# A change to a kernel

A Trainium2 kernel in raw Bass. Each change is traced through the code before it is run; then its result is given, and at the end why.

## The inputs

From the reference program:

~~~python
kernel_name = 'mk_adj_preln_d1_adj_1024_567e30'
_drawn_inputs = setup_inputs
def setup_inputs(seed: int = 0):
    np.random.seed(seed)
    _w = jnp.asarray
    def _rec_inputs():
        import jax
        import jax.numpy as jnp
        _gk = jax.random.key(seed)
        x = -0.0003929 + 0.9999 * jax.random.normal(jax.random.fold_in(_gk, 1), (32, 512, 1024), jnp.float32)
        _a = jax.random.bernoulli(jax.random.fold_in(_gk, 2), 0.0625, (512, 512))
        _a = jnp.logical_or(_a, jnp.swapaxes(_a, -1, -2))
        _a = jnp.logical_or(_a, jnp.eye(512, dtype=bool))
        _af = _a.astype(jnp.float32)
        _af = _af * jax.random.uniform(jax.random.fold_in(_gk, 3), (512, 512), jnp.float32, 0.05, 0.198159)
        adj = _af
        return x, adj
    x, adj = _rec_inputs()
    def _L0_gnn_setup():
        import jax, jax.numpy as jnp
        import numpy as np
        NEG_SLOPE = 0.01
        key = jax.random.key(seed)
        k1, k2, k3, k4, k5 = jax.random.split(key, 5)
        B, C, N, O = (32, 512, 1024, 512)
        x = jax.random.normal(k1, (B, C, N), dtype=jnp.float32)
        wq = jax.random.normal(k2, (C,), dtype=jnp.float32) * (1.0 / np.sqrt(C))
        wk = jax.random.normal(k3, (C,), dtype=jnp.float32) * (1.0 / np.sqrt(C))
        wm = jax.random.normal(k4, (O, C), dtype=jnp.float32) * (1.0 / np.sqrt(C))
        bm = jax.random.normal(k5, (O,), dtype=jnp.float32) * 0.01
        return {'x': x, 'wq': wq, 'wk': wk, 'wm': wm, 'bm': bm}
    _L0_gnn_all = _L0_gnn_setup()
    _L0_gnn_in = {k: v for k, v in _L0_gnn_all.items() if k in ('wq', 'wk', 'bm', )}
    del _L0_gnn_all
    return {
        "x": x,
        "adj": adj,
        "L0_gnn_wq": _L0_gnn_in["wq"],
        "L0_gnn_wk": _L0_gnn_in["wk"],
        "L0_gnn_bm": _L0_gnn_in["bm"],
    }
def setup_inputs(seed=0):
    import zlib
    import numpy as np
    out = dict(_drawn_inputs(seed))
    spreads = {}
    factors = {'L0_gnn_wq': 8.0, 'L0_gnn_wk': 8.0, 'L0_gnn_bm': 8.0}
    for name, (base, spread) in spreads.items():
        noise = np.random.default_rng([zlib.crc32(name.encode()), seed]).standard_normal(out[name].shape)
        drawn = base * np.exp(spread * noise) if base else spread * noise
        out[name] = jnp.asarray(drawn.astype(out[name].dtype))
    for name, factor in factors.items():
        out[name] = (out[name] * factor).astype(out[name].dtype)
    return out
~~~

## The kernel

This version passes the check below. Lines that stand in the diff are not repeated here, as marked.

~~~python
import concourse.bass as bass
from concourse import mybir
from contextlib import ExitStack
def preln_graph_attention_kernel(
    nc: bass.Bass,
    x: bass.AP,
    adj: bass.AP,
    wq: bass.AP,
    wk: bass.AP,
    bm: bass.AP,
    out: bass.AP,
):
    f32, f16, bf16, u32 = mybir.dt.float32, mybir.dt.float16, mybir.dt.bfloat16, mybir.dt.uint32
    ALU = mybir.AluOpType
    ACT = mybir.ActivationFunctionType
    AX = mybir.AxisListType
    NB, C, N = x.shape
    O = adj.shape[0]
    P = 128
    CT, OT, NT = C // P, O // P, N // P
    MH = 512
    HALVES = N // MH
    GROUPS = HALVES * OT
    XS = 3
    OB = 4
    WC = O + 2
    WB = WC // 2
    EPS = 1e-5
    SLOPE = 0.01
    ATT_SCALE = 2.0 ** 15
    Z_CAP = 80.0
    MIN_SCALE = 2.0 ** -120
    EXPONENT_BITS = 0x7F800000
    q_dram = nc.dram_tensor("q_row", [N], f32).ap()
    ab_dram = nc.dram_tensor("ab_rows", [2, N], f32).ap()
    ctx = ExitStack()
    with ctx:
        def sb(name, shape, dt):
            return ctx.enter_context(nc.sbuf_tensor(name, shape, dt))
        def sem(name):
            return ctx.enter_context(nc.semaphore(name))
# ... lines 42 to 59 stand in the diff
        rs1 = sb("rs1", [P, CT], f32)
# ... lines 61 to 67 stand in the diff
        e_col = sb("e_col", [P, 2, NT], f32)
        den = sb("den", [P, NT], f32)
        rden = sb("rden", [P, NT], f32)
        ab_col = sb("ab_col", [P, 2, NT], f32)
# ... lines 72 to 78 stand in the diff
        at = 2 * OT * C + 2 * C
        ident = prep[:, at:at + P]
        qk_w = prep[:, at + P:at + P + 2 * CT].rearrange("p (j c) -> p j c", j=2)
        qk_ws = prep[:, at + P + 8:at + P + 8 + 2 * CT].rearrange("p (j c) -> p j c", j=2)
        amax = prep[:, at + P + 16:at + P + 22]
# ... lines 84 to 94 stand in the diff
        s_wT = sem("adj_transposed")
        s_whi = sem("w_hi_ready")
        s_w_ready = sem("w_ready")
        s_stats = sem("stats_ready")
        s_mv = sem("mean_var_ready")
        s_rs = sem("rstd_step")
        s_rstd = sem("rstd_ready")
        s_xn = sem("xn_ready")
        s_hhi = sem("h_hi_ready")
        s_h = sem("h_ready")
        s_ydone = sem("y_done")
        s_yhi = sem("y_hi_ready")
        s_y = sem("y_ready")
        s_qk = sem("qk_ready")
        s_qout = sem("q_in_dram")
        s_qbc = sem("q_spread")
        s_qmax = sem("qmax_step")
        s_z = sem("z_step")
        s_e = sem("e_ready")
        s_den = sem("den_ready")
        s_rden = sem("rden_ready")
        s_ab = sem("ab_ready")
        s_about = sem("ab_in_dram")
        s_abbc = sem("ab_spread")
        s_a = sem("att_a_ready")
        s_af = sem("att_f_ready")
# ... lines 121 to 166 stand in the diff
                    sp.dma_start(ab_dram.rearrange("j (p t) -> p j t", t=NT), ab_col[:, :, :]).then_inc(s_about, 16)
                    sp.wait_ge(s_about, (s + 2) * 16)
# ... lines 169 to 181 stand in the diff
        @block.gpsimd
# ... lines 183 to 313 stand in the diff
            step.then_inc(s_prep, 1)
            dve.wait_ge(s_prep, 1)
            nc.vector.tensor_scalar(amax_g, amax, MIN_SCALE, None, ALU.max).then_inc(s_prep, 1)
            dve.wait_ge(s_prep, 2)
            nc.vector.tensor_scalar(pow2.bitcast(u32), amax_g.bitcast(u32), EXPONENT_BITS, None,
                                    ALU.bitwise_and).then_inc(s_prep, 1)
            dve.wait_ge(s_prep, 3)
            nc.vector.reciprocal(inv2, pow2).then_inc(s_prep, 1)
            nc.vector.tensor_scalar(out_scale[:, :], pow2[:, 0:OT], 1.0 / ATT_SCALE, None, ALU.mult)
            nc.vector.tensor_copy(qk_scale[:, :], pow2[:, OT:OT + 2])
            dve.wait_ge(s_prep, 4)
            for o in range(OT):
                nc.vector.tensor_scalar(adj_s[:, o, :], adj_f[:, o, :], inv2[:, o:o + 1], None, ALU.mult)
            for j in range(2):
                step = nc.vector.tensor_scalar(qk_ws[:, j, :], qk_w[:, j, :], inv2[:, OT + j:OT + j + 1], None,
# ... lines 329 to 446 stand in the diff
            pe.wait_ge(s_ident, 2)
            pe.wait_ge(s_prep, 5)
            for c in range(CT):
# ... lines 450 to 487 stand in the diff
def kernel(**inputs):
    import numpy as _np
    import concourse.bacc as _bacc
    from concourse import mybir as _mybir
    from concourse.bass_utils import run_bass_kernel_spmd as _run
    nc = _bacc.Bacc("TRN2", target_bir_lowering=False, num_devices=1)
    arrays, args = {}, []
    for name in _INS:
        a = _np.ascontiguousarray(inputs[name])
        arrays[f"in_{name}_dram"] = a
        args.append(nc.dram_tensor(f"in_{name}_dram", a.shape, _mybir.dt.from_np(a.dtype), kind="ExternalInput").ap())
    shape = _np.shape(inputs['x'])
    args.append(nc.dram_tensor("out_0_dram", shape, _mybir.dt.float32, kind="ExternalOutput").ap())
    preln_graph_attention_kernel(nc, *args)
    r = _run(nc, [arrays], core_ids=[0])
    return r.results[0]["out_0_dram"]
~~~

## The check

Each version is built for the chip and then run in the instruction-level simulator with its race detector on. The run must end, and the outputs must be finite and agree with the reference within bounds. A version can fail by a data race, a semaphore race, a deadlock, NaN or inf, wrong values, a read of memory that it has not written, or a refusal by the build. The simulator fills memory that was never written with NaN and refuses most reads of bytes that still belong to an earlier tile.

## Change 1, to the kernel above

~~~diff
--- before.py
+++ after.py
@@ -42,18 +42,18 @@
         x_sb = sb("x_sb", [P, XS, CT, N], f32)
         h_sb = sb("h_sb", [P, 2, CT, N], f16)
         y_sb = sb("y_sb", [P, 2, 2, NT, WC], f16)
-        att_sb = sb("att_sb", [P, 2, HALVES, 2, NT, MH], f16)
+        att_sb = sb("att_sb", [P, 2, 2, NT, N], f16)
         w_sb = sb("w_sb", [P, 2, CT, WC], f16)
         rows = sb("rows", [P, 2, N], f32)
         xn = sb("xn", [P, 2, N], f32)
-        att_a = sb("att_a", [P, 2, MH], f32)
-        att_f = sb("att_f", [P, 2, MH], f32)
-        relu_out = sb("relu_out", [P, 2, MH], f32)
+        att_a = sb("att_a", [P, 2, N], f32)
+        att_f = sb("att_f", [P, 2, N], f32)
         unused = sb("unused", [P, 2, N], bf16)
         stats = sb("stats", [P, CT, 2, 6], f32)
         mean_var = sb("mean_var", [P, CT, 2], f32)
         var_eps = sb("var_eps", [P, CT], f32)
         minus_half = sb("minus_half", [P, CT], f32)
+        minus_one = sb("minus_one", [P, CT], f32)
         three_halves = sb("three_halves", [P, CT], f32)
         eps = sb("eps", [P, CT], f32)
         rs0 = sb("rs0", [P, CT], f32)
@@ -61,7 +61,8 @@
         rs2 = sb("rs2", [P, CT], f32)
         rs3 = sb("rs3", [P, CT], f32)
         rstd = sb("rstd", [P, CT], f32)
-        qk_col = sb("qk_col", [P, 2, NT], f32)
+        shift = sb("shift", [P, CT], f32)
+        qk_col = sb("qk_col", [P, 2, 2, NT], f32)
         qmax = sb("qmax", [P, 3], f32)
         z_col = sb("z_col", [P, 2, NT], f32)
         r_col = sb("r_col", [P, NT], f32)
@@ -72,7 +73,7 @@
         bias = sb("bias", [P, OT], f32)
         out_scale = sb("out_scale", [P, OT], f32)
         qk_scale = sb("qk_scale", [P, 2], f32)
-        prep = att_sb[:, :, :, :, :, :].rearrange("p a b c d e -> p (a b c d e)").bitcast(f32)
+        prep = att_sb[:, 0, :, :, :].rearrange("p a t m -> p (a t m)").bitcast(f32)
         adj_f = prep[:, 0:OT * C].rearrange("p (o c) -> p o c", o=OT)
         adj_s = prep[:, OT * C:2 * OT * C].rearrange("p (o c) -> p o c", o=OT)
         qk_all = prep[:, 2 * OT * C:2 * OT * C + 2 * C].rearrange("p (j c) -> p j c", j=2)
@@ -84,11 +85,13 @@
         amax_g = prep[:, at + P + 24:at + P + 30]
         pow2 = prep[:, at + P + 32:at + P + 38]
         inv2 = prep[:, at + P + 40:at + P + 46]
+        h_one = att_sb[:, 1, :, 0:CT, :]
         psY = ctx.enter_context(nc.psum_tensor("psY", [P, 2, 2, 512], f32))
         psO = ctx.enter_context(nc.psum_tensor("psO", [P, OB, MH], f32))
         x_loaded = [[sem(f"x_loaded{o}_{p}") for p in range(2)] for o in range(CT)]
         x_stored = [sem(f"x_stored{o}") for o in range(OT)]
-        s_w = sem("weights_loaded")
+        s_adj = [sem(f"adj_loaded{o}") for o in range(OT)]
+        s_w = sem("vectors_loaded")
         s_prep = sem("prep_step")
         s_ident = sem("ident_ready")
         s_const = sem("const_ready")
@@ -121,46 +124,58 @@
         s_ahi = sem("att_hi_ready")
         s_att = sem("att_ready")
         s_odone = sem("out_done")
-        s_relu = sem("out_bank_free")
-        s_added = sem("relu_out_free")
+        s_relu = sem("relu_ready")
+        s_added = sem("residual_added")
         block = ctx.enter_context(nc.Block())
         def slots(eng, slot):
-            slot(-1, 1)
-            with eng.Fori(0, (NB - 2) // 2) as i:
+            for s in (-1, 0, 1):
+                slot(s, s % 2)
+            with eng.Fori(0, (NB - 4) // 2) as i:
                 for par in range(2):
-                    slot(eng.snap(2 * i + par), par)
-            slot(NB - 2, 0)
-            slot(NB - 1, 1)
-        def last(s):
+                    slot(eng.snap(2 * i + (2 + par)), par)
+            for s in (NB - 2, NB - 1):
+                slot(s, s % 2)
+        def ahead(s):
             return NB - 1 - s if isinstance(s, int) else 2
-        def x_tile(eng, b, o, lo=0, hi=N):
+        def is_slot(s, *which):
+            return isinstance(s, int) and s in which
+        def tiles_before(b):
+            return 0 if is_slot(b, 0, 1) else NT // 2
+        def x_tile(b, o, lo=0, hi=N):
             if isinstance(b, int):
                 return x_sb[:, b % XS, o, lo:hi]
             return x_sb[:, bass.ds(b, 1), o, lo:hi]
         def x_slot(eng, b):
             return b if isinstance(b, int) else eng.snap(b % XS)
+        def h_of(b):
+            return h_one if is_slot(b, 1) else h_sb
+        def flat(b, ap):
+            return ap if isinstance(b, int) else ap.rearrange("p (a n) -> p a n", a=1)
         @block.sync
         def _(sp):
-            sp.dma_start(adj_f, adj.rearrange("(t p) c -> p t c", p=P)).then_inc(s_w, 16)
-            for j, w in enumerate((wq, wk)):
-                sp.dma_start(qk_all[:, j, :], w.rearrange("(a c) -> a c", a=1).broadcast_to([P, C])).then_inc(s_w, 16)
-            def load_x(b, par, need_store):
+            for o in range(OT):
+                sp.dma_start(adj_f[:, o, :], adj[o * P:(o + 1) * P, :]).then_inc(s_adj[o], 16)
+            def load_x(b, par, stored):
+                xs = x_slot(sp, b)
                 for o in range(CT):
-                    if need_store is not None:
-                        sp.wait_ge(x_stored[o], need_store)
+                    if not is_slot(b, 0, 1, 2):
+                        sp.wait_ge(x_stored[o], stored)
                     src = x[b, o * P:(o + 1) * P, :] if isinstance(b, int) else \
                         x[bass.ds(b, 1), o * P:(o + 1) * P, :].rearrange("b p n -> p b n")
-                    sp.dma_start(x_tile(sp, x_slot(sp, b), o), src).then_inc(x_loaded[o][par], 16)
-            load_x(0, 0, None)
-            load_x(1, 1, None)
+                    sp.dma_start(x_tile(xs, o), src).then_inc(x_loaded[o][par], 16)
+            load_x(0, 0, 0)
+            load_x(1, 1, 0)
             def slot(s, par):
-                if last(s) >= 2 and not (isinstance(s, int) and s < 0):
+                xs = None if is_slot(s, -1) else x_slot(sp, s)
+                att_made = (s + 1) * NT if isinstance(s, int) else sp.snap((s + 1) * NT)
+                if ahead(s) >= 2 and not is_slot(s, -1):
                     load_x(s + 2, par, s * 16)
-                if last(s) >= 1:
+                if ahead(s) >= 1:
                     sp.wait_ge(s_qk, s + 2)
-                    sp.dma_start(q_dram.rearrange("(p t) -> p t", t=NT), qk_col[:, 0, :]).then_inc(s_qout, 16)
+                    sp.dma_start(q_dram.rearrange("(p t) -> p t", t=NT), qk_col[:, 1 - par, 0, :]).then_inc(s_qout, 16)
                     sp.wait_ge(s_qout, (s + 2) * 16)
-                    sp.wait_ge(s_att, (s + 1) * 2 * NT)
+                    if not is_slot(s, -1):
+                        sp.wait_ge(s_att, att_made)
                     sp.dma_start(rows[:, 0, :], q_dram.rearrange("(a n) -> a n", a=1).broadcast_to([P, N]))\
                       .then_inc(s_qbc, 16)
                     sp.wait_ge(s_ab, s + 2)
@@ -169,13 +184,12 @@
                     sp.dma_start(rows[:, :, :],
                                  ab_dram.rearrange("(a j) n -> a j n", a=1).broadcast_to([P, 2, N]))\
                       .then_inc(s_abbc, 16)
-                if not (isinstance(s, int) and s < 0):
-                    xs = x_slot(sp, s)
+                if not is_slot(s, -1):
                     for o in range(OT):
-                        sp.wait_ge(s_added, s * GROUPS + (2 + GROUPS - OT + o + 1))
+                        sp.wait_ge(s_added, s * GROUPS + (CT + GROUPS - OT + o + 1))
                         dst = out[s, o * P:(o + 1) * P, :] if isinstance(s, int) else \
                             out[bass.ds(s, 1), o * P:(o + 1) * P, :].rearrange("b p n -> p b n")
-                        sp.dma_start(dst, x_tile(sp, xs, o)).then_inc(x_stored[o], 16)
+                        sp.dma_start(dst, x_tile(xs, o)).then_inc(x_stored[o], 16)
             slots(sp, slot)
             for o in range(OT):
                 sp.wait_ge(x_stored[o], 16 * NB)
@@ -183,131 +197,176 @@
         def _(pool):
             nc.gpsimd.memset(ident, 0.0).then_inc(s_ident, 1)
             nc.gpsimd.memset(minus_half[:, :], -0.5)
+            nc.gpsimd.memset(minus_one[:, :], -1.0)
             nc.gpsimd.memset(three_halves[:, :], 1.5)
             nc.gpsimd.memset(eps[:, :], EPS).then_inc(s_const, 1)
-            nc.gpsimd.memset(relu_out[:, 0, :], 0.0).then_inc(s_added, 1)
-            nc.gpsimd.memset(relu_out[:, 1, :], 0.0).then_inc(s_added, 1)
             pool.wait_ge(s_ident, 1)
             nc.gpsimd.affine_select(out=ident, in_=ident, compare_op=ALU.not_equal, fill=1.0, base=0,
                                     pattern=[[-1, P]], channel_multiplier=1).then_inc(s_ident, 1)
             pool.wait_ge(s_const, 1)
             def inverse_root(b):
+                STEPS = 8
                 pool.wait_ge(s_mv, b + 1)
                 nc.gpsimd.tensor_tensor(var_eps[:, :], mean_var[:, :, 1], eps[:, :], ALU.add).then_inc(s_rs, 1)
-                pool.wait_ge(s_rs, b * 6 + 1)
+                pool.wait_ge(s_rs, b * STEPS + 1)
                 nc.gpsimd.tensor_tensor(rs0[:, :], var_eps[:, :], minus_half[:, :], ALU.pow).then_inc(s_rs, 1)
-                pool.wait_ge(s_rs, b * 6 + 2)
+                pool.wait_ge(s_rs, b * STEPS + 2)
                 nc.gpsimd.tensor_tensor(rs1[:, :], var_eps[:, :], rs0[:, :], ALU.mult).then_inc(s_rs, 1)
-                pool.wait_ge(s_rs, b * 6 + 3)
+                pool.wait_ge(s_rs, b * STEPS + 3)
                 nc.gpsimd.tensor_tensor(rs2[:, :], rs1[:, :], rs0[:, :], ALU.mult).then_inc(s_rs, 1)
-                pool.wait_ge(s_rs, b * 6 + 4)
+                pool.wait_ge(s_rs, b * STEPS + 4)
                 nc.gpsimd.tensor_tensor(rs3[:, :], rs2[:, :], minus_half[:, :], ALU.mult).then_inc(s_rs, 1)
-                pool.wait_ge(s_rs, b * 6 + 5)
+                pool.wait_ge(s_rs, b * STEPS + 5)
                 nc.gpsimd.tensor_tensor(rs1[:, :], rs3[:, :], three_halves[:, :], ALU.add).then_inc(s_rs, 1)
-                pool.wait_ge(s_rs, b * 6 + 6)
-                nc.gpsimd.tensor_tensor(rstd[:, :], rs1[:, :], rs0[:, :], ALU.mult).then_inc(s_rstd, 1)
+                pool.wait_ge(s_rs, b * STEPS + 6)
+                nc.gpsimd.tensor_tensor(rstd[:, :], rs1[:, :], rs0[:, :], ALU.mult).then_inc(s_rs, 1)
+                pool.wait_ge(s_rs, b * STEPS + 7)
+                nc.gpsimd.tensor_tensor(rs3[:, :], mean_var[:, :, 0], rstd[:, :], ALU.mult).then_inc(s_rs, 1)
+                pool.wait_ge(s_rs, b * STEPS + 8)
+                nc.gpsimd.tensor_tensor(shift[:, :], rs3[:, :], minus_one[:, :], ALU.mult).then_inc(s_rstd, 1)
             inverse_root(0)
             def slot(s, par):
-                if last(s) >= 2:
+                if ahead(s) >= 2:
                     inverse_root(s + 2)
-                if isinstance(s, int) and s < 0:
-                    return
-                xs = x_slot(pool, s)
-                for g in range(GROUPS):
-                    half, o = divmod(g, OT)
-                    pool.wait_ge(s_relu, s * GROUPS + (CT + g + 1))
-                    xt = x_tile(pool, xs, o, half * MH, (half + 1) * MH)
-                    nc.gpsimd.tensor_tensor(xt, xt, relu_out[:, g % 2, :], ALU.add).then_inc(s_added, 1)
             slots(pool, slot)
         @block.scalar
         def _(act):
-            act.dma_start(bias[:, :], bm.rearrange("(t p) -> p t", p=P), allow_slow_non_contiguous=True).then_inc(s_w, 16)
+            for j, w in enumerate((wq, wk)):
+                act.dma_start(qk_all[:, j, :], w.rearrange("(a c) -> a c", a=1).broadcast_to([P, C])).then_inc(s_w, 16)
             for j, w in enumerate((wq, wk)):
                 act.dma_start(qk_w[:, j, :], w.rearrange("(t p) -> p t", p=P), allow_slow_non_contiguous=True)\
                    .then_inc(s_w, 16)
+            act.dma_start(bias[:, :], bm.rearrange("(t p) -> p t", p=P), allow_slow_non_contiguous=True)\
+               .then_inc(s_w, 16)
             for c in range(CT):
-                act.wait_ge(s_wT, c + 1)
+                act.wait_ge(s_wT, CT)
                 nc.scalar.activation(w_sb[:, 0, c, 0:O], psO[:, c, :], ACT.Copy).then_inc(s_whi, 1)
-            def h_hi(b, o):
-                act.wait_ge(s_xn, b * CT + (o + 1))
-                nc.scalar.activation(h_sb[:, 0, o, :], xn[:, o % 2, :], ACT.Relu).then_inc(s_hhi, 1)
-            def exps(b):
+            def h_hi(b, o, xs):
+                if o == 0:
+                    act.wait_ge(s_rstd, b + 1)
+                if not is_slot(b, 0, 1):
+                    act.wait_ge(s_h, b * CT + (o - 1))
+                    nc.scalar.activation(flat(b, xn[:, o % 2, :]), x_tile(xs, o), ACT.Identity,
+                                         bias=shift[:, o:o + 1], scale=rstd[:, o:o + 1]).then_inc(s_xn, 1)
+                nc.scalar.activation(flat(b, h_of(b)[:, 0, o, :]), x_tile(xs, o), ACT.Relu,
+                                     bias=shift[:, o:o + 1], scale=rstd[:, o:o + 1]).then_inc(s_hhi, 1)
+            def exps(b, par):
+                q = qk_col[:, par, 0, :]
                 act.wait_ge(s_z, b * 2 + 2)
+                nc.scalar.activation(rows[:, 1, :], rows[:, 0, :], ACT.Exp, bias=qmax[:, 2:3], scale=SLOPE)
                 nc.scalar.activation(r_col[:, :], z_col[:, 1, :], ACT.Exp)
-                nc.scalar.activation(e_col[:, 0, :], qk_col[:, 0, :], ACT.Exp, bias=qmax[:, 1:2])
-                nc.scalar.activation(e_col[:, 1, :], qk_col[:, 0, :], ACT.Exp, bias=qmax[:, 2:3], scale=SLOPE)
-                nc.scalar.activation(rows[:, 1, :], rows[:, 0, :], ACT.Exp, bias=qmax[:, 2:3], scale=SLOPE)
                 nc.scalar.activation(rows[:, 0, :], rows[:, 0, :], ACT.Exp, bias=qmax[:, 1:2]).then_inc(s_e, 1)
-            def a_part(b, half, t):
-                i = half * NT + t
-                if isinstance(b, int) and b == 0 and i < 2:
-                    pass
-                else:
-                    act.wait_ge(s_af, b * 2 * NT + (i - 1))
+                nc.scalar.activation(e_col[:, 0, :], q, ACT.Exp, bias=qmax[:, 1:2])
+                nc.scalar.activation(e_col[:, 1, :], q, ACT.Exp, bias=qmax[:, 2:3], scale=SLOPE).then_inc(s_e, 1)
+            def att_a_part(b, par, t):
                 if t == 0:
                     act.wait_ge(s_abbc, b * 16 + 16)
-                nc.scalar.activation(att_a[:, i % 2, :], rows[:, 0, half * MH:(half + 1) * MH], ACT.Copy,
+                if not (is_slot(b, 0) and t < 2):
+                    act.wait_ge(s_af, b * NT + (t - 1))
+                nc.scalar.activation(att_a[:, t % 2, :], rows[:, 0, :], ACT.Copy,
                                      scale=e_col[:, 0, t:t + 1]).then_inc(s_a, 1)
-            def att_hi(b, par, half, t):
-                i = half * NT + t
-                act.wait_ge(s_af, b * 2 * NT + (i + 1))
-                nc.scalar.activation(att_sb[:, par, half, 0, t, :], att_f[:, i % 2, :], ACT.Copy)\
-                  .then_inc(s_ahi, 1)
+            def att_hi(b, par, t):
+                act.wait_ge(s_af, b * NT + (t + 1))
+                nc.scalar.activation(att_sb[:, par, 0, t, :], att_f[:, t % 2, :], ACT.Copy).then_inc(s_ahi, 1)
+            def att_steps(b, par, lo, hi):
+                for t in range(lo, hi, 2):
+                    for step in (att_a_part, att_hi):
+                        for u in (t, t + 1):
+                            step(b, par, u)
+                            yield
             def y_hi(b, par, t):
                 act.wait_ge(s_ydone, b * NT + (t + 1))
                 nc.scalar.activation(y_sb[:, par, 0, t, :].rearrange("p (j c) -> p j c", j=2),
                                      psY[:, t % 2, :, 0:WB], ACT.Copy).then_inc(s_yhi, 1)
             def relu(s, g):
                 act.wait_ge(s_odone, s * GROUPS + (g + 1))
-                act.wait_ge(s_added, s * GROUPS + (g + 1))
-                nc.scalar.activation(relu_out[:, g % 2, :], psO[:, g % OB, :], ACT.Relu,
+                nc.scalar.activation(psO[:, g % OB, :], psO[:, g % OB, :], ACT.Relu,
                                      bias=bias[:, g % OT:g % OT + 1],
                                      scale=out_scale[:, g % OT:g % OT + 1]).then_inc(s_relu, 1)
             for o in range(CT):
-                h_hi(0, o)
+                h_hi(0, o, 0)
             def slot(s, par):
-                first = isinstance(s, int) and s < 0
-                for t in range(0, NT, 2):
-                    if not first:
-                        a_part(s, 1, t)
-                        a_part(s, 1, t + 1)
-                        att_hi(s, par, 1, t)
-                    if last(s) >= 1:
-                        y_hi(s + 1, 1 - par, t)
-                    if not first:
-                        att_hi(s, par, 1, t + 1)
-                    if last(s) >= 1:
-                        y_hi(s + 1, 1 - par, t + 1)
-                if last(s) >= 1:
-                    exps(s + 1)
-                if not first:
-                    for g in range(3):
+                if is_slot(s, -1):
+                    for t in range(NT):
+                        y_hi(0, 0, t)
+                        if t >= 4:
+                            h_hi(1, t - 4, 1)
+                    return
+                steps = att_steps(s, par, tiles_before(s), NT)
+                for t in range(NT if ahead(s) >= 1 else 0):
+                    if is_slot(s, 0) and t == 2:
+                        exps(0, 0)
+                    if not is_slot(s, 0):
+                        next(steps, None)
+                        if tiles_before(s) == 0:
+                            next(steps, None)
+                    y_hi(s + 1, 1 - par, t)
+                for _ in steps:
+                    pass
+                xs = x_slot(act, s + 2) if ahead(s) >= 2 else None
+                relu(s, 0)
+                if is_slot(s, 0):
+                    for g in (1, 2, 3):
                         relu(s, g)
-                if last(s) >= 2:
                     for o in range(CT):
-                        h_hi(s + 2, o)
-                if not first:
-                    for g in range(3, 5):
-                        relu(s, g)
-                if last(s) >= 1:
-                    for t in range(0, NT, 2):
-                        a_part(s + 1, 0, t)
-                        a_part(s + 1, 0, t + 1)
-                        att_hi(s + 1, 1 - par, 0, t)
-                        att_hi(s + 1, 1 - par, 0, t + 1)
-                        if t == 4 and not first:
-                            relu(s, 5)
-                elif not first:
+                        h_hi(2, o, xs)
+                    relu(s, 4)
+                    exps(1, 1)
+                else:
+                    if ahead(s) >= 1:
+                        exps(s + 1, 1 - par)
+                    relu(s, 1)
+                    if ahead(s) >= 2:
+                        h_hi(s + 2, 0, xs)
+                        h_hi(s + 2, 1, xs)
+                    relu(s, 2)
+                    if ahead(s) >= 2:
+                        h_hi(s + 2, 2, xs)
+                        h_hi(s + 2, 3, xs)
+                    relu(s, 3)
+                    relu(s, 4)
+                if ahead(s) >= 1:
+                    steps = att_steps(s + 1, 1 - par, 0, tiles_before(s + 1))
+                    for _ in range(4):
+                        next(steps, None)
                     relu(s, 5)
-                if not first:
-                    relu(s, 6)
-                    relu(s, 7)
+                    for _ in steps:
+                        pass
+                else:
+                    relu(s, 5)
+                relu(s, 6)
+                relu(s, 7)
             slots(act, slot)
         @block.vector
         def _(dve):
-            dve.wait_ge(s_w, 16 * 6)
+            def layer_stats(b, par, o, xs):
+                dve.wait_ge(x_loaded[o][par], b * 8 + (16 - 8 * par))
+                for j in range(2):
+                    step = nc.vector.bn_stats(stats[:, o, j, :], x_tile(xs, o, j * 512, (j + 1) * 512))
+                if o < CT - 1:
+                    return
+                step.then_inc(s_stats, 1)
+                dve.wait_ge(s_stats, b + 1)
+                dve.nop(nofuse=True)
+                for o in range(CT):
+                    step = nc.vector.bn_aggr(mean_var[:, o, :], stats[:, o, :, :].rearrange("p a b -> p (a b)"))
+                step.then_inc(s_mv, 1)
+            def layer_norm(b, o):
+                if o == 0:
+                    dve.wait_ge(s_rstd, b + 1)
+                if not (b == 0 and o < 2):
+                    dve.wait_ge(s_h, b * CT + (o - 1))
+                nc.vector.tensor_scalar(xn[:, o % 2, :], x_tile(b, o), mean_var[:, o, 0:1], rstd[:, o:o + 1],
+                                        ALU.subtract, ALU.mult).then_inc(s_xn, 1)
+            def h_lo(b, o):
+                dve.wait_ge(s_xn, b * CT + (o + 1))
+                dve.wait_ge(s_hhi, b * CT + (o + 1))
+                nc.vector.scalar_tensor_tensor(h_of(b)[:, 1, o, :], xn[:, o % 2, :], 0.0,
+                                               h_of(b)[:, 0, o, :], ALU.max, ALU.subtract).then_inc(s_h, 1)
             for o in range(OT):
+                dve.wait_ge(s_adj[o], 16)
                 nc.vector.reduce_max(amax[:, o:o + 1], adj_f[:, o, :], AX.X, apply_absolute_value=True)
+            dve.wait_ge(s_w, 16 * 5)
             for j in range(2):
                 step = nc.vector.reduce_max(amax[:, OT + j:OT + j + 1], qk_all[:, j, :], AX.X,
                                             apply_absolute_value=True)
@@ -329,118 +388,156 @@
                                                ALU.mult)
             step.then_inc(s_prep, 1)
             dve.wait_ge(s_prep, 5)
-            nc.vector.tensor_copy(w_sb[:, 0, :, O:WC].rearrange("p c j -> p j c"), qk_ws).then_inc(s_prep, 1)
+            w_vec = [w_sb[:, i, :, O:WC].rearrange("p c j -> p j c") for i in range(2)]
+            nc.vector.tensor_copy(w_vec[0], qk_ws).then_inc(s_prep, 1)
+            layer_stats(0, 0, 0, 0)
             dve.wait_ge(s_prep, 6)
-            nc.vector.tensor_tensor(w_sb[:, 1, :, O:WC].rearrange("p c j -> p j c"), qk_ws,
-                                    w_sb[:, 0, :, O:WC].rearrange("p c j -> p j c"), ALU.subtract)
+            nc.vector.tensor_tensor(w_vec[1], qk_ws, w_vec[0], ALU.subtract)
+            for o in range(1, CT):
+                layer_stats(0, 0, o, 0)
             for c in range(CT):
                 dve.wait_ge(s_whi, c + 1)
                 nc.vector.tensor_tensor(w_sb[:, 1, c, 0:O], psO[:, c, :], w_sb[:, 0, c, 0:O], ALU.subtract)\
-                  .then_inc(s_relu, 1)
-            def layer_stats(b, par):
-                xs = x_slot(dve, b)
-                for o in range(CT):
-                    dve.wait_ge(x_loaded[o][par], b * 8 + (16 - 8 * par))
-                    for j in range(2):
-                        step = nc.vector.bn_stats(stats[:, o, j, :],
-                                                  x_tile(dve, xs, o, j * 512, (j + 1) * 512))
-                step.then_inc(s_stats, 1)
-                dve.wait_ge(s_stats, b + 1)
-                dve.nop(nofuse=True)
-                for o in range(CT):
-                    step = nc.vector.bn_aggr(mean_var[:, o, :], stats[:, o, :, :].rearrange("p a b -> p (a b)"))
-                step.then_inc(s_mv, 1)
-            def layer_norm(b):
-                xs = x_slot(dve, b)
-                dve.wait_ge(s_rstd, b + 1)
-                for pair in range(0, CT, 2):
-                    for o in (pair, pair + 1):
-                        if not (isinstance(b, int) and b == 0 and o < 2):
-                            dve.wait_ge(s_h, b * CT + (o - 1))
-                        nc.vector.tensor_scalar(xn[:, o % 2, :] if isinstance(b, int) else xn[:, o % 2:o % 2 + 1, :],
-                                                x_tile(dve, xs, o), mean_var[:, o, 0:1], rstd[:, o:o + 1],
-                                                ALU.subtract, ALU.mult).then_inc(s_xn, 1)
-                    for o in (pair, pair + 1):
-                        dve.wait_ge(s_hhi, b * CT + (o + 1))
-                        nc.vector.scalar_tensor_tensor(h_sb[:, 1, o, :], xn[:, o % 2, :], 0.0,
-                                                       h_sb[:, 0, o, :], ALU.max, ALU.subtract)\
-                          .then_inc(s_h, 1)
-            def att_sum(b, half, t):
-                i = half * NT + t
-                if t == 0:
-                    dve.wait_ge(s_abbc, b * 16 + 16)
-                dve.wait_ge(s_a, b * 2 * NT + (i + 1))
-                if not (isinstance(b, int) and b == 0 and i < 2):
-                    dve.wait_ge(s_att, b * 2 * NT + (i - 1))
-                nc.vector.scalar_tensor_tensor(att_f[:, i % 2, :], rows[:, 1, half * MH:(half + 1) * MH],
-                                               e_col[:, 1, t:t + 1], att_a[:, i % 2, :], ALU.mult, ALU.max)\
-                  .then_inc(s_af, 1)
-            def att_lo(b, par, half, t):
-                i = half * NT + t
-                dve.wait_ge(s_ahi, b * 2 * NT + (i + 1))
-                nc.vector.tensor_tensor(att_sb[:, par, half, 1, t, :], att_f[:, i % 2, :],
-                                        att_sb[:, par, half, 0, t, :], ALU.subtract).then_inc(s_att, 1)
+                  .then_inc(s_added, 1)
+            for o in (0, 2):
+                for step in (layer_norm, h_lo):
+                    step(0, o)
+                    step(0, o + 1)
             def y_lo(b, par, t):
                 dve.wait_ge(s_yhi, b * NT + (t + 1))
-                step = nc.vector.tensor_tensor(qk_col[:, :, t], psY[:, t % 2, 1, WB - 2:WB], qk_scale[:, :], ALU.mult)
+                step = nc.vector.tensor_tensor(qk_col[:, par, :, t], psY[:, t % 2, 1, WB - 2:WB], qk_scale[:, :],
+                                               ALU.mult)
                 if t == NT - 1:
                     step.then_inc(s_qk, 1)
                 nc.vector.tensor_tensor(y_sb[:, par, 1, t, :].rearrange("p (j c) -> p j c", j=2),
                                         psY[:, t % 2, :, 0:WB],
                                         y_sb[:, par, 0, t, :].rearrange("p (j c) -> p j c", j=2),
                                         ALU.subtract).then_inc(s_y, 1)
-            def q_max(b):
+            def q_max(b, par):
                 dve.wait_ge(s_qbc, b * 16 + 16)
                 nc.vector.reduce_max(qmax[:, 0:1], rows[:, 0, :], AX.X).then_inc(s_qmax, 1)
                 dve.wait_ge(s_qmax, b + 1)
-                nc.vector.tensor_scalar(z_col[:, 0, :], qk_col[:, 1, :], qmax[:, 0:1], 1.0 - SLOPE,
+                nc.vector.tensor_scalar(z_col[:, 0, :], qk_col[:, par, 1, :], qmax[:, 0:1], 1.0 - SLOPE,
                                         ALU.add, ALU.mult).then_inc(s_z, 1)
                 nc.vector.tensor_scalar(qmax[:, 1:2], qmax[:, 0:1], -1.0, None, ALU.mult)
                 nc.vector.tensor_scalar(qmax[:, 2:3], qmax[:, 0:1], -SLOPE, None, ALU.mult)
                 dve.wait_ge(s_z, b * 2 + 1)
                 nc.vector.tensor_scalar(z_col[:, 1, :], z_col[:, 0, :], Z_CAP, None, ALU.min).then_inc(s_z, 1)
-            def denominators(b):
-                dve.wait_ge(s_e, b + 1)
-                for t in range(NT):
-                    if not (isinstance(b, int) and b == 0 and t < 2):
-                        dve.wait_ge(s_den, b * NT + (t - 1))
-                    nc.vector.scalar_tensor_tensor(unused[:, t % 2, :], rows[:, 0, :], r_col[:, t:t + 1],
-                                                   rows[:, 1, :], ALU.mult, ALU.max,
-                                                   accum_out=den[:, t:t + 1]).then_inc(s_den, 1)
+            def denominator(b, t):
+                if t == 0:
+                    dve.wait_ge(s_e, b * 2 + 1)
+                if not (is_slot(b, 0) and t < 2):
+                    dve.wait_ge(s_den, b * NT + (t - 1))
+                nc.vector.scalar_tensor_tensor(unused[:, t % 2, :], rows[:, 0, :], r_col[:, t:t + 1],
+                                               rows[:, 1, :], ALU.mult, ALU.max,
+                                               accum_out=den[:, t:t + 1]).then_inc(s_den, 1)
+            def a_and_b(b):
                 dve.wait_ge(s_den, b * NT + NT)
                 nc.vector.reciprocal(rden[:, :], den[:, :]).then_inc(s_rden, 1)
                 dve.wait_ge(s_rden, b + 1)
                 nc.vector.tensor_scalar(ab_col[:, 1, :], rden[:, :], ATT_SCALE, None, ALU.mult)
                 nc.vector.scalar_tensor_tensor(ab_col[:, 0, :], rden[:, :], ATT_SCALE, r_col[:, :],
                                                ALU.mult, ALU.mult).then_inc(s_ab, 1)
-            layer_stats(0, 0)
-            layer_norm(0)
+            def att_sum(b, par, t):
+                if t == 0:
+                    dve.wait_ge(s_e, b * 2 + 2)
+                dve.wait_ge(s_a, b * NT + (t + 1))
+                if not (is_slot(b, 0) and t < 2):
+                    dve.wait_ge(s_att, b * NT + (t - 1))
+                nc.vector.scalar_tensor_tensor(att_f[:, t % 2, :], rows[:, 1, :], e_col[:, 1, t:t + 1],
+                                               att_a[:, t % 2, :], ALU.mult, ALU.max).then_inc(s_af, 1)
+            def att_lo(b, par, t):
+                dve.wait_ge(s_ahi, b * NT + (t + 1))
+                nc.vector.tensor_tensor(att_sb[:, par, 1, t, :], att_f[:, t % 2, :],
+                                        att_sb[:, par, 0, t, :], ALU.subtract).then_inc(s_att, 1)
+            def att_steps(b, par, lo, hi):
+                for t in range(lo, hi, 2):
+                    for step in (att_sum, att_lo):
+                        for u in (t, t + 1):
+                            step(b, par, u)
+                            yield
+            def add(s, g, xs):
+                half, o = divmod(g, OT)
+                dve.wait_ge(s_relu, s * GROUPS + (g + 1))
+                xt = x_tile(xs, o, half * MH, (half + 1) * MH)
+                nc.vector.tensor_tensor(xt, flat(s, psO[:, g % OB, :]), xt, ALU.add).then_inc(s_added, 1)
             def slot(s, par):
-                first = isinstance(s, int) and s < 0
-                for t in range(0, NT, 2):
-                    if not first:
-                        att_sum(s, 1, t)
-                        att_sum(s, 1, t + 1)
-                        att_lo(s, par, 1, t)
-                    if last(s) >= 1:
-                        y_lo(s + 1, 1 - par, t)
-                    if not first:
-                        att_lo(s, par, 1, t + 1)
-                    if last(s) >= 1:
-                        y_lo(s + 1, 1 - par, t + 1)
-                if last(s) >= 2:
-                    layer_stats(s + 2, par)
-                if last(s) >= 1:
-                    q_max(s + 1)
-                    denominators(s + 1)
-                if last(s) >= 2:
-                    layer_norm(s + 2)
-                if last(s) >= 1:
-                    for t in range(0, NT, 2):
-                        att_sum(s + 1, 0, t)
-                        att_sum(s + 1, 0, t + 1)
-                        att_lo(s + 1, 1 - par, 0, t)
-                        att_lo(s + 1, 1 - par, 0, t + 1)
+                if is_slot(s, -1):
+                    for t in range(NT):
+                        y_lo(0, 0, t)
+                        if t < CT:
+                            layer_stats(1, 1, t, 1)
+                        elif t < CT + 2:
+                            o = (t - CT) * 2
+                            for step in (layer_norm, h_lo):
+                                step(1, o)
+                                step(1, o + 1)
+                    return
+                steps = att_steps(s, par, tiles_before(s), NT)
+                for t in range(NT if ahead(s) >= 1 else 0):
+                    if is_slot(s, 0):
+                        if t == 1:
+                            q_max(0, 0)
+                        if 3 <= t < 7:
+                            denominator(0, 2 * (t - 3))
+                            denominator(0, 2 * (t - 3) + 1)
+                        if t == 7:
+                            a_and_b(0)
+                    else:
+                        next(steps, None)
+                        if tiles_before(s) == 0:
+                            next(steps, None)
+                    y_lo(s + 1, 1 - par, t)
+                for _ in steps:
+                    pass
+                xs = x_slot(dve, s)
+                if ahead(s) >= 2:
+                    xs2 = x_slot(dve, s + 2)
+                    for o in range(CT):
+                        layer_stats(s + 2, par, o, xs2)
+                if is_slot(s, 0):
+                    for g in range(4):
+                        add(s, g, xs)
+                    for o in range(CT):
+                        h_lo(2, o)
+                    q_max(1, 1)
+                    add(s, 4, xs)
+                    for t in range(NT):
+                        denominator(1, t)
+                    a_and_b(1)
+                    for g in range(5, GROUPS):
+                        add(s, g, xs)
+                    return
+                if ahead(s) >= 1:
+                    q_max(s + 1, 1 - par)
+                add(s, 0, xs)
+                if ahead(s) >= 1:
+                    for t in range(NT // 2):
+                        denominator(s + 1, t)
+                add(s, 1, xs)
+                if ahead(s) >= 1:
+                    for t in range(NT // 2, NT):
+                        denominator(s + 1, t)
+                    a_and_b(s + 1)
+                add(s, 2, xs)
+                if ahead(s) >= 2:
+                    h_lo(s + 2, 0)
+                    h_lo(s + 2, 1)
+                add(s, 3, xs)
+                if ahead(s) >= 2:
+                    h_lo(s + 2, 2)
+                    h_lo(s + 2, 3)
+                if ahead(s) >= 1:
+                    steps = att_steps(s + 1, 1 - par, 0, tiles_before(s + 1))
+                    for g in (4, 5):
+                        for _ in range(4):
+                            next(steps, None)
+                        add(s, g, xs)
+                else:
+                    add(s, 4, xs)
+                    add(s, 5, xs)
+                add(s, 6, xs)
+                add(s, 7, xs)
             slots(dve, slot)
         @block.tensor
         def _(pe):
@@ -450,38 +547,45 @@
                 for o in range(OT):
                     step = nc.tensor.transpose(psO[:, c, o * P:(o + 1) * P], adj_s[:, o, c * P:(c + 1) * P], ident)
                 step.then_inc(s_wT, 1)
-            pe.wait_ge(s_relu, CT)
-            def y_gemm(b):
+            pe.wait_ge(s_added, CT)
+            def y_gemm(b, par):
                 for t in range(NT):
-                    if not (isinstance(b, int) and b == 0 and t < 2):
+                    if not (is_slot(b, 0) and t < 2):
                         pe.wait_ge(s_y, b * NT + (t - 1))
                     for c in range(CT):
                         if t == 0:
                             pe.wait_ge(s_h, b * CT + (c + 1))
                         for n, (hp, wp) in enumerate(((0, 0), (0, 1), (1, 0))):
                             for j in range(2):
-                                step = nc.tensor.matmul(psY[:, t % 2, j, 0:WB], h_sb[:, hp, c, t:N:NT],
+                                step = nc.tensor.matmul(psY[:, t % 2, j, 0:WB], h_of(b)[:, hp, c, t:N:NT],
                                                         w_sb[:, wp, c, j * WB:(j + 1) * WB],
                                                         start=(c == 0 and n == 0), stop=(c == CT - 1 and n == 2))
                     step.then_inc(s_ydone, 1)
+            def out_part(s, par, g, t):
+                half, o = divmod(g, OT)
+                if t == 0:
+                    pe.wait_ge(s_added, s * GROUPS + (g + 1))
+                if g == 0:
+                    pe.wait_ge(s_y, s * NT + (t + 1))
+                    pe.wait_ge(s_att, s * NT + (t + 1))
+                for n, (yp, ap) in enumerate(((0, 0), (0, 1), (1, 0))):
+                    step = nc.tensor.matmul(psO[:, g % OB, :], y_sb[:, par, yp, t, o * P:(o + 1) * P],
+                                            att_sb[:, par, ap, t, half * MH:(half + 1) * MH],
+                                            start=(t == 0 and n == 0), stop=(t == NT - 1 and n == 2))
+                if t == NT - 1:
+                    step.then_inc(s_odone, 1)
             def out_gemm(s, par):
-                for g in range(GROUPS):
-                    half, o = divmod(g, OT)
-                    pe.wait_ge(s_relu, s * GROUPS + (g + 1))
+                if tiles_before(s) == 0:
                     for t in range(NT):
-                        if g == 0:
-                            pe.wait_ge(s_y, s * NT + (t + 1))
-                        if o == 0:
-                            pe.wait_ge(s_att, s * 2 * NT + (half * NT + t + 1))
-                        for n, (yp, ap) in enumerate(((0, 0), (0, 1), (1, 0))):
-                            step = nc.tensor.matmul(psO[:, g % OB, :], y_sb[:, par, yp, t, o * P:(o + 1) * P],
-                                                    att_sb[:, par, half, ap, t, :],
-                                                    start=(t == 0 and n == 0), stop=(t == NT - 1 and n == 2))
-                    step.then_inc(s_odone, 1)
+                        for g in range(OT):
+                            out_part(s, par, g, t)
+                for g in range(OT if tiles_before(s) == 0 else 0, GROUPS):
+                    for t in range(NT):
+                        out_part(s, par, g, t)
             def slot(s, par):
-                if last(s) >= 1:
-                    y_gemm(s + 1)
-                if not (isinstance(s, int) and s < 0):
+                if ahead(s) >= 1:
+                    y_gemm(s + 1, 1 - par)
+                if not is_slot(s, -1):
                     out_gemm(s, par)
             slots(pe, slot)
 _INS = ['x', 'adj', 'L0_gnn_wq', 'L0_gnn_wk', 'L0_gnn_bm']
~~~

### Trace

**1. Hunks in order.**
- Buffers: `att_sb` is [P,2,2,NT,N]; `att_a` and `att_f` widen to N; `relu_out` goes; `minus_one` and `shift` are new; `qk_col` is doubled.
- `prep` covers only `att_sb[:, 0]`; `h_one` is new in `att_sb[:, 1]`.
- Semaphores: `s_adj[o]` is added; `s_w` has 5 DMAs; `s_relu` and `s_added` change meaning.
- Slots: -1, 0 and 1 are peeled, then a loop, then NB-2 and NB-1.
- SP: loads per tile, a parity in `qk_col`, a new store threshold.
- Pool: `shift` is added; the residual add leaves.
- ACT: writes the normalised x (`xn`) itself for b>=2, does relu in place in `psO`, splits `s_e`.
- DVE: takes the residual add; stages are interleaved.
- PE: `h_of(b)`; tile-outer order for slots 0 and 1.

**2. Space in bytes per partition.** x_sb 49152, h_sb 16384, y_sb 32896, att_sb 65536, w_sb 8224, rows 8192, xn 8192, att_a 8192, att_f 8192 and unused 4096 sum to 209056. The small tiles are stats 192, mean_var 32, eleven [P,CT] tiles 176, qk_col 128, qmax 12, z_col 64, r_col 32, e_col 64, den and rden 64, ab_col 64, and bias, out_scale and qk_scale 40: 868. The total is 209924 against about 212,800. Padding 27 small tiles to 32 bytes cannot use the remaining space of about 2,900.

**3. Aliases.** `prep` holds 8192 floats and its last index is 5120+128+46=5294, so it ends inside `att_sb[:, 0]`. `h_one` is in the other half. Does `att_hi(0,0,t)` destroy live prep data? It follows `y_hi(0, 0, t)`, hence PE's transposes and all DVE prep. Does `att_hi(1,1,0)` destroy `h_one` under `y_gemm(1)`? ACT has passed `relu(0, g)`, whose `s_odone` comes after `y_gemm(1)` in PE order.

**4. Slot range.** The loop has 14 trips and s runs 2..29; b=s+2 ends at 31. `load_x(s+2)` waits `x_stored` >= 16s, meaning batch s-1, the owner of the same x slot. `x_loaded` gives 16 for b=0 and 1, and 32 for b=2. Dynamic x tiles are [P,1,n] and `flat` gives psO, xn and h the same shape.

**5. Pool.** Eight `s_rs` increments per batch match waits b*8+1..8. `rs3` is rewritten after its reader was waited for. Can `shift` be overwritten under ACT? `inverse_root(b)` waits `s_mv` b+1; DVE reaches those statistics after `h_lo(b-1, 3)`, which waited `s_hhi` b*4. The same chain protects `mean_var` and the last read of `rs3`. The result -mean*rstd suits `scale*x+bias`.

**6. Weights and PSUM banks.** `s_w` reaches 80, equal to 16*5. The DVE adds 4 to `s_added` in prep. PE's group G waits for G+1: 4 plus adds 0..G-4, so bank G%4 is free. SP's threshold 8s+4+4+o+1 names add 4+o. `s_relu` starts at zero and `add` waits 8s+g+1. ACT writes fp32 in PSUM; DVE has one PSUM input and one SBUF input. In tile-outer order four open groups occupy four banks, so no start flag clears another group.

**7. Slot -1 for deadlock.** After `y_lo(0,4)`, DVE's `h_lo(1,1)` needs `h_hi(1,1)`, which follows `y_hi(0,5)`. That needs PE t=5, hence `s_y`>=4, already 5. After `y_lo(0,5)`, `h_lo(1,3)` needs `h_hi(1,3)` after `y_hi(0,7)`; PE t=7 needs `s_y`>=6, which is met. `h_hi(1,0)` needs `s_rstd` 2 from the statistics at t=3. No cycle.

**8. Slot 0.** SP's q spread needs `s_qk` 1. DVE does `q_max(0)` at t=1, ACT `exps(0)` at t=2, DVE denominators at t=3..6 and `a_and_b(0)` at t=7. SP then spreads ab; both sides run 16 attention steps. ACT's `h_hi(2,2)` needs `s_h` 9, supplied after add 3; its relus 0..3 were issued before. `add(0,4)` needs relu 4, which precedes `exps(1,1)`.

**9. A middle slot, s=2.** Eight attention yields pair with eight y tiles. ACT's tile 4 product, DVE's sum 4, ACT's hi 4, DVE's lo 4 come in that order; y_hi 2 needs y_lo 0 only. Later `h_hi(4,2)` needs `h_lo(4,0)`, issued after add 2, whose relu 2 ACT issued earlier. relu 5 comes after two tiles of batch 3 and DVE's add 5 after four; ACT never waits on add 5 there. Slot 31 skips every next-batch branch and finishes tiles 4..7. Slot 1 takes two yields per y tile, 16 in all.

**10. Shared producers.** `s_xn` is incremented by DVE for b=0,1 and by ACT from b=2. Can a wait be met by the wrong one? ACT reaches b=2 after `y_gemm(1)` consumed `s_h` 8, so all eight DVE increments have landed.

**11. Buffer reuse.** `h_hi(b)` waits `s_h` b*4+o-1, freeing `xn[:, o%2]`; relu(s,0) proves `y_gemm(s+1)` done before `h_sb` is rewritten. The q spread waits `s_att` 8(s+1), so rows are free. `qk_col` parity reuse follows DVE's wait `s_e` b*2+2. `att_f` is freed by `s_att` b*8+t-1.

**12. `e_col` on ACT.** `e_col` is now written after the first `s_e` increment, and `att_a_part` reads it as a scale after waiting `s_abbc`. Does that cover it? In ordinary slots `a_and_b(s+1)` follows `add(s,1)`, which needs relu 1, issued after `exps`: covered. Batch 0 is covered by y_hi(1,2) through y_lo to y_hi(1,4). For batch 1, `a_and_b(1)` follows `add(0,4)`, before `exps(1,1)` in ACT order, so no semaphore covers the write. Relus 5, 6 and 7 lie between write and read on ACT's strict FIFO. The Trainium skill's VectorE page records a stale ScalarE `scale` operand for consecutive instructions and says one intervening DVE op removes staleness; for ACT it states no such count. This remains the one thin place.

**13. Weighing.** Counts, banks, aliases and order close. The riskiest access is the batch 1 read of `e_col[:, 0, t]`, separated from its writer by `relu(s, 5)`, `relu(s, 6)` and `relu(s, 7)` in queue order. The forecast is a pass, with a data race there as the main alternative.

Verdict before the run: it passes the check (chance of passing: 77 in 100).

### Result

The version failed with a data race.

~~~text
RaceCondition: Single-core race (core 0)
READ(e_col) without proper synchronization with prior op WRITE(e_col) which is Activation instruction #71, but this READ is only synchronized with Activation instructions through #70.
Prior Instruction I-704 : ACT Activation out=[dt.float32@e_col_set:[[16, 128], [1, 8]]] in=[dt.float32@qk_col_set+16:[[32, 128], [1, 8]], dt.float32@qmax_set+1:[[3, 128], [1, 1]], 1, 0] func=ActivationFunctionType.Exp 
Current Instruction I-714 : ACT Activation wait:S[att_f_ready]>=7 out=[dt.float32@att_a_set:[[2048, 128], [1, 1024]]] in=[dt.float32@rows_set:[[2048, 128], [1, 1024]], 0, dt.float32@e_col_set:[[16, 128], [1, 1]], 0] func=ActivationFunctionType.Copy  update:S[att_a_ready]++1
~~~

## Trying a fix

Step 12 found it: write I-704 (Activation #71) fills `e_col[:, 0, :]` for batch 1, and read I-714, covered through #70, is its `att_a_part` at t=0 (wait 7 = 8+0-1). A repair must supply `s_e` 4; the shared first-tile branch covers every batch.

~~~diff
--- before.py
+++ after.py
@@ -262,4 +262,5 @@
                 if t == 0:
                     act.wait_ge(s_abbc, b * 16 + 16)
+                    act.wait_ge(s_e, b * 2 + 2)
                 if not (is_slot(b, 0) and t < 2):
                     act.wait_ge(s_af, b * NT + (t - 1))
~~~

The second `s_e` increment of `exps(b)` sits on the activation after the `e_col[:, 0, :]` write, so waiting for `b * 2 + 2` covers that write. ACT issued both increments earlier, so no cycle arises, and the next batch's increments follow the wait in ACT's own order. No count or space changes. The remaining risk is another fault that the first one hid in the middle slots, such as the buffers now shared across stages. Chance of passing: 83 in 100.

The patched version passed the check.

The pass confirms that a wait for `s_e` at `b * 2 + 2` gives the batch 1 read its missing path, and that no second fault lay behind it in the check; the patched version was not run on a chip. The patch cures the fault and keeps the whole change. It also holds the first product for the `e_col[:, 1, :]` write, which that read does not need. The try's "must" is too strong: a separate increment on the `e_col[:, 0, :]` write, waited for before the first product, would also supply the path.

## Why change 1 failed

Deciding rule, for a ScalarE pair like the one in the message: the read needs a semaphore path from its writer or an explicit drain between the two; queue order is neither. Before the change the `e_col` writes stood ahead of the one `s_e` increment, so `s_ab` and `s_abbc` carried them. The Trainium skill's VectorE page reports a stale read where a ScalarE accumulator output is the next instruction's `scale` operand. Here the writer is a plain output and four instructions intervene, so whether a chip would read stale data is not shown.

The trace in hindsight. Step 12 reached the exact pair, noted "no semaphore covers the write", and then step 13 closed it on "in queue order". It took intervening ACT instructions for synchronisation, although the page it cited gives the one-instruction exception for a DVE op. The printed code showed the gap: the wait on `s_abbc` 32 descends from `s_e` 3, `s_af` 7 belongs to batch 0, and before the read nothing on ACT waits for `s_e` 4 or for anything that follows relus 5 to 7.

Step 12 also listed three intervening instructions; with the `e_col[:, 1, :]` write there are four. Its coverage of ordinary slots holds, since `add(s, 1)` waits for relu 1, issued after `exps`.

Step 2 named 27 small tiles; its own list has 24, which leaves the space conclusion intact. Step 3 called 5294 the last index of `prep` in use; it is the exclusive end of the `inv2` slice, so the last index is 5293, and its conclusion stands.

To carry over. When a change moves a semaphore increment ahead of later writes on the same engine, trace each later write to its reader through an increment at or after that write, in every peeled slot as well as the loop; instructions lying between them on ScalarE do not supply that path by queue order alone.
